# A change to a kernel

A Trainium2 kernel in raw Bass for eight cores. Each change is traced through the code before it is run; then its result is given, and at the end why.

## The inputs

From the reference program:

~~~python
kernel_name = 'mk_macaron_d1_jaxref_1024_bc037f'
def setup_inputs(seed: int = 0):
    np.random.seed(seed)
    _w = jnp.asarray
    def _L0_attn_setup():
        import jax, jax.numpy as jnp
        import numpy as np
        B, N, D = (4, 4096, 1024)
        H, F = (16, 256)
        HD = D // H
        EPS_ATTN = 1e-08
        EPS_LN = 1e-05
        def _layernorm(x, gamma, beta):
            mu = jnp.mean(x, axis=-1, keepdims=True)
            var = jnp.var(x, axis=-1, keepdims=True)
            return (x - mu) * jax.lax.rsqrt(var + EPS_LN) * gamma + beta
        key = jax.random.key(seed)
        ks = jax.random.split(key, 10)
        def kaiming(k, shape):
            fan_in = shape[1]
            return jax.random.normal(k, shape, jnp.float32) * jnp.sqrt(2.0 / fan_in)
        pm = jax.random.normal(ks[0], (H, HD, F), jnp.float32)
        return {'x': jax.random.normal(ks[1], (B, N, D), jnp.float32), 'proj': pm, 'w_qkv': kaiming(ks[2], (3 * D, D)), 'w_out': kaiming(ks[3], (D, D)), 'b_out': jnp.zeros((D,), jnp.float32), 'gamma': jnp.ones((D,), jnp.float32), 'beta': jnp.zeros((D,), jnp.float32), 'w1': kaiming(ks[4], (4 * D, D)), 'b1': jnp.zeros((4 * D,), jnp.float32), 'w2': kaiming(ks[5], (D, 4 * D)), 'b2': jnp.zeros((D,), jnp.float32)}
    _L0_attn_in = _L0_attn_setup()
    def _L0_ffn_setup():
        import jax, jax.numpy as jnp
        import numpy as np
        B, T, C = (2, 2048, 1024)
        E, F = (8, 1024)
        FS = 2048
        TOP_K = 2
        key = jax.random.key(seed)
        ks = jax.random.split(key, 6)
        s = lambda *d: 1.0 / np.sqrt(d[-1])
        return {'hidden_tensor': jax.random.normal(ks[0], (B, T, C), jnp.float32), 'w_router': jax.random.normal(ks[1], (E, C), jnp.float32) * s(C), 'w1_stack': jax.random.normal(ks[2], (E, F, C), jnp.float32) * s(C), 'w2_stack': jax.random.normal(ks[3], (E, C, F), jnp.float32) * s(F), 'ws1': jax.random.normal(ks[4], (FS, C), jnp.float32) * s(C), 'ws2': jax.random.normal(ks[5], (C, FS), jnp.float32) * s(FS)}
    _L0_ffn_in = _L0_ffn_setup()
    _d = {
        "L0_attn_x": _L0_attn_in["x"],
        "L0_attn_proj": _L0_attn_in["proj"],
        "L0_attn_w_qkv": _L0_attn_in["w_qkv"],
        "L0_attn_w_out": _L0_attn_in["w_out"],
        "L0_attn_b_out": _L0_attn_in["b_out"],
        "L0_attn_gamma": _L0_attn_in["gamma"],
        "L0_attn_beta": _L0_attn_in["beta"],
        "L0_attn_w1": _L0_attn_in["w1"],
        "L0_attn_b1": _L0_attn_in["b1"],
        "L0_attn_w2": _L0_attn_in["w2"],
        "L0_attn_b2": _L0_attn_in["b2"],
        "L0_ffn_w_router": _L0_ffn_in["w_router"],
        "L0_ffn_w1_stack": _L0_ffn_in["w1_stack"],
        "L0_ffn_w2_stack": _L0_ffn_in["w2_stack"],
        "L0_ffn_ws1": _L0_ffn_in["ws1"],
        "L0_ffn_ws2": _L0_ffn_in["ws2"],
    }
    _x0 = _d["L0_attn_x"]
    _d["L0_attn_x"] = jax.random.normal(jax.random.fold_in(jax.random.key(seed), 1), (8, 2048, 1024), dtype=_x0.dtype)
    del _x0
    return _d
~~~

## The kernel

This version passes the check below. Parts that the changes do not touch are left out, as marked.

~~~python
import numpy as np
import concourse.bass as bass
import concourse.mybir as mybir
from contextlib import ExitStack
from concourse.bass_utils import run_bass_kernel_spmd
# ... lines 6 to 11 stand in the diff
NCORES = 8
D = 1024
T = 2048
NCH = 8
# ... lines 16 to 22 left out
SLOTS = 39 * 128
# ... lines 24 to 33 left out
    def up(self, name, key, by=1):
        self.now[name] = self.now.get(name, 0) + by
        self.table[name, key] = self.now[name]
        return self.sem(name), by
    def at(self, name, key):
        if self.known is None:
            return self.sem(name), 1
        return self.sem(name), self.known[name, key]
# ... lines 42 to 63 left out
    for _ in range(2):
# ... lines 65 to 68 left out
def build_once(nc, stack, tables):
# ... lines 70 to 78 left out
    d_w1all = nc.dram_tensor("w1all", [NE, D, D], F32, kind="ExternalInput").ap()
    d_w2all = nc.dram_tensor("w2all", [NE, D, D], F32, kind="ExternalInput").ap()
    d_brow = nc.dram_tensor("brow", [128, 512], F32, kind="ExternalInput").ap()
    d_tri = nc.dram_tensor("tri", [128, 256], F32, kind="ExternalInput").ap()
    d_rk = nc.dram_tensor("rk", [128, 576], F32, kind="ExternalInput").ap()
    d_b1c = nc.dram_tensor("b1c", [128, 32], F32, kind="ExternalInput").ap()
    d_gb = nc.dram_tensor("gb", [128, 2 * D], F32, kind="ExternalInput").ap()
    d_idf = nc.dram_tensor("idf", [128, 128], F32, kind="ExternalInput").ap()
    d_csts = nc.dram_tensor("csts", [128, 8], F32, kind="ExternalInput").ap()
    d_out = nc.dram_tensor("o", [T, D], F32, kind="ExternalOutput").ap()
    d_x1 = nc.dram_tensor("x1s", [T, D], F32).ap()
# ... lines 90 to 97 stand in the diff
    yT = nc.alloc_sbuf_tensor("yT", [128, NCH, T], BF16)
    P = nc.alloc_sbuf_tensor("P", [128, 65536], U8)
    Q = nc.alloc_sbuf_tensor("Q", [128, 65536], U8)
    W = nc.alloc_sbuf_tensor("W", [128, 32768], U8)
    pb, qb, wb = nc.lookup_mloc(P).addr, nc.lookup_mloc(Q).addr, nc.lookup_mloc(W).addr
    yb = nc.lookup_mloc(yT).addr
    at_ = nc.alloc_sbuf_tensor_at
    whole = at_("whole", [128, qb - pb + 65536], U8, offset=pb)
    ro = (0, qb - pb)
# ... lines 107 to 129 stand in the diff
    wv = at_("wvs", [128, 8, D], BF16, offset=pb + 32768)
    vv = at_("vv", [128, 8, NTILE, 2, 65], BF16, offset=qb)
    att = [at_(f"att{p}", [128, T], BF16, offset=qb + 4160 * p) for p in range(8)]
# ... lines 133 to 135 left out
    pst = [at_(f"pst{i}", [128, 256], BF16, offset=sa + 2048 + 512 * i) for i in range(2)]
# ... lines 137 to 139 left out
    kf = [at_(f"kf{i}", [128, 4, 512], BF16, offset=wb + 4096 * i) for i in range(3)]
# ... lines 141 to 147 left out
    x1t = [at_(f"x1t{i}", [128, D], F32, offset=qb + 32768 + 4096 * i) for i in range(3)]
    n3 = [at_(f"n3_{i}", [128, D], BF16, offset=qb + 45056 + 2048 * i) for i in range(2)]
    xn4 = [at_(f"xn4_{i}", [128, D], F32, offset=qb + 49152 + 4096 * i) for i in range(2)]
    xTf4 = at_("xTf4", [128, 8, 128], F32, offset=qb + 57344)
    id32 = nc.alloc_sbuf_tensor("id32", [128, 128], F32)
    idbf = nc.alloc_sbuf_tensor("idbf", [128, 128], BF16)
    tri = nc.alloc_sbuf_tensor("tri_s", [128, 256], BF16)
    rk = nc.alloc_sbuf_tensor("rk_s", [128, 576], F32)
    wr = nc.alloc_sbuf_tensor("wr", [128, 8, 8], F32)
    b1s = nc.alloc_sbuf_tensor("b1s", [128, 32], F32)
    cst = nc.alloc_sbuf_tensor("cst", [128, 8], F32)
    gam = nc.alloc_sbuf_tensor("gam", [128, 2 * D], BF16)
    bias4 = nc.alloc_sbuf_tensor("bias4", [128, 512], BF16)
# ... lines 161 to 165 left out
    wk = nc.alloc_sbuf_tensor("wk", [128, 16, 8], F32)
    oh = [nc.alloc_sbuf_tensor(f"oh{i}", [128, 16, 8], F32) for i in range(2)]
    mm_ = nc.alloc_sbuf_tensor("msum", [128, 16, 8], BF16)
    ct = [nc.alloc_sbuf_tensor(f"ct{i}", [128, 16, 8], F32) for i in range(2)]
    mx = [nc.alloc_sbuf_tensor(f"mx{i}", [128, 16], F32) for i in range(2)]
    tx = nc.alloc_sbuf_tensor("tx", [128, 16], F32)
    gt = [nc.alloc_sbuf_tensor(f"gt{i}", [128, 16], F32) for i in range(2)]
    tb = nc.alloc_sbuf_tensor("tb", [128, 8, 16], F32)
    te = nc.alloc_sbuf_tensor("te", [128, 8], F32)
    ti = nc.alloc_sbuf_tensor("ti", [128, 8], F32)
# ... lines 176 to 186 stand in the diff
    ts = lambda t: slice(t * TAU, (t + 1) * TAU)
    cs = lambda c: slice(c * 128, (c + 1) * 128)
    hs = lambda h: slice(h * 512, (h + 1) * 512)
    NORMS = [("L0", b) for b in range(4)] + [("L1", b) for b in range(4)] + [("L2", j) for j in range(16)]
    NORMS += [(tag, j) for j in range(16) for tag in ("L3", "L4")]
    norm_no = {key: n for n, key in enumerate(NORMS)}
    def applied(tag, i):
        if tag == "L0":
            return "xn", (0, 4 * i + 3)
        if tag == "L1":
            return "L1_y", 4 * i + 3
        return ("xn", (1, i)) if tag == "L4" else ("n_in", (tag, i))
    def bank(pe, key):
        ps = R.take(key)
# ... lines 201 to 203 left out
    as_bf = lambda ps: ps[:, 0:512].bitcast(BF16)
    tile8 = lambda ap: ap.rearrange("p (c m) -> p c m", m=128)
    def tensor(pe):
# ... lines 207 to 213 stand in the diff
        def router(F, j):
            pe.wait_ge(*at("xT", (F, j)))
            src = xTf4 if F else xTf0[j % 2]
            for c in range(NCH):
                mm = pe.matmul(PK[0][:, 8 * j:8 * j + 8], src[:, c, :], wr[:, c, :], start=(c == 0), stop=(c == 7))
            mm.then_inc(*up("R_mm", (F, j)))
        def turn(tag, j, src):
            ps = bank(pe, ("T", tag, j))
            pe.wait_ge(*at(f"{tag}_y", j))
            for c in range(NCH):
                mm = pe.transpose(as_bf(ps)[:, cs(c)], src[:, cs(c)], idbf[:])
            mm.then_inc(*up("T_mm", ("T", tag, j)))
# ... lines 226 to 237 left out
        def fill(F, b):
            if b == 0:
                pe.wait_ge(*at("ws1_in", (F, 1)))
            for g in range(8):
# ... lines 242 to 249 left out
                if g == 0:
                    pe.wait_ge(*at("yT", ("T32", F, 4 * b + 3 if F == 0 or b < 3 else 14)))
                if g == 0 and F == 1 and b == 3:
                    pe.wait_ge(*at("yT", ("T32", 1, 15)))
                for half in range(2):
                    fc = 2 * g + half
                    for kk in range(NCH):
# ... lines 257 to 262 stand in the diff
                pe.wait_ge(*at("ws2_in", (F, 1)))
            for q in range(4):
                ps = bank(pe, ("f2", F, b, q))
                for fc in range(16):
                    if q == 0 and fc % 2 == 0:
                        pe.wait_ge(*at("sq", (F, b, fc // 2)))
                    for half in range(2):
# ... lines 270 to 291 stand in the diff
                if p == 0:
                    pe.wait_ge(*at("eadr", F))
                sorted_pass(F, p)
        def values(j):
# ... lines 296 to 300 left out
            for kk in range(NCH):
                for half in range(2):
                    mm = pe.matmul(ps[:, hs(half)], yT[:, kk, cs(j)], wv[:, kk, hs(half)],
                                   start=(kk == 0), stop=(kk == 7))
            mm.then_inc(*up("v_mm", j))
        def project(i, t):
            ps = bank(pe, ("proj", i, t))
            for side, p in ((0, i), (1, i - 1)):
                if 0 <= p < 8:
                    if side == 0 and t == 0:
                        pe.wait_ge(*at(f"wqk_in{p % 3}", p))
                    for kk in range(NCH):
                        mm = pe.matmul(ps[:, hs(side)], wqk[p % 3][:, kk, cs(1 - side)], yT[:, kk, ts(t)],
                                       start=(kk == 0), stop=(kk == 7))
            mm.then_inc(*up("proj_mm", (i, t)))
        def feature(i, t):
            n = 4 * i + t
            pe.wait_ge(*at("kq", (i, t)))
            if i < 8:
                if t == 0:
                    pe.wait_ge(*at(f"pbd_in{i % 2}", i))
                for g in range(2):
                    ps = bank(pe, ("f", n, g))
                    for u in range(2):
                        mm = pe.matmul(ps[:, hs(u)], kq[n % 2][:, 0, cs(2 * g + u)], pbd[i % 2][:],
                                       start=True, stop=True)
                    mm.then_inc(*up("f_mm", (n, g)))
            if i > 0:
                if t == 0:
                    pe.wait_ge(*at(f"pst_in{(i - 1) % 2}", i - 1))
                for g in range(2):
                    ps = bank(pe, ("f", n, 2 + g))
                    for u in range(2):
                        mm = pe.matmul(ps[:, hs(u)], pst[(i - 1) % 2][64 * u:64 * u + 64, cs(g)],
                                       kq[n % 2][64 * u:64 * u + 64, 1, :], start=True, stop=True)
                    mm.then_inc(*up("f_mm", (n, 2 + g)))
        def collect(i, t):
            n = 4 * i + t
            if i > 0:
# ... lines 340 to 343 left out
                for u in range(2):
                    for g in range(2):
                        if u == 0:
                            pe.wait_ge(*at("feat", (n, 2 + g)))
                        mm = pe.matmul(ps[:, hs(u)], kvst[p % 2][:, 2 * u + g, :], qf[n % 3][:, 2 * g + u, :],
                                       start=(g == 0), stop=(g == 1))
                mm.then_inc(*up("num_mm", n))
            if i < 8:
# ... lines 352 to 356 left out
                for q in range(4):
                    if q % 2 == 0:
                        pe.wait_ge(*at("feat", (n, q // 2)))
                    for fc in range(4):
                        mm = pe.matmul(PK[i % 2][:, 65 * fc:65 * fc + 65], kf[n % 3][:, q, cs(fc)],
# ... lines 362 to 371 left out
        def residual(ps, j, row):
            for c in range(NCH):
                pe.matmul(ps[:, cs(c)], yT[:, c, cs(j)], idbf[:], start=False, stop=False)
            for half in range(2):
                o = 64 * row + 32 * half
                mm = pe.matmul(ps[:, hs(half)], tri[o:o + 2, 128:256], bias4[o:o + 2, :],
# ... lines 378 to 394 left out
        def mlp():
            for t in range(4):
                for g in range(16):
# ... lines 398 to 405 left out
                    for half in range(2):
                        for kk in range(NCH):
                            mm = pe.matmul(ps[:, hs(half)], mw1[g // 2 % 4][:, kk, cs(2 * (g % 2) + half)],
# ... lines 409 to 442 left out
    def vector(v):
# ... lines 444 to 454 left out
        def to_x32(F, j):
# ... lines 456 to 462 left out
            dst = xTf4 if F else xTf0[j % 2]
# ... lines 464 to 472 left out
            v.tensor_tensor(wk[:], lg[:], bc8(mx[r][:]), ALU.is_ge).then_inc(*up("route", ("wk", (F, r, 0))))
            v.wait_ge(*at("route", ("wk", (F, r, 0))))
            v.tensor_tensor(wk[:], wk[:], be8(desc), ALU.mult).then_inc(*up("route", ("wk", (F, r, 1))))
# ... lines 476 to 478 left out
            v.tensor_tensor(oh[r][:], wk[:], bc8(tx[:]), ALU.is_equal).then_inc(*up("route", ("oh", (F, r))))
# ... lines 480 to 482 left out
            v.tensor_copy(lg[:].rearrange("p a b -> p (a b)"), PK[0][:, 0:128]).then_inc(*up("route", ("lg", (F, 0))))
            v.wait_ge(*at("route", ("lg", (F, 0))))
            choose(F, 0)
            v.scalar_tensor_tensor(lg[:], oh[0][:], -1e30, lg[:], ALU.mult, ALU.add).then_inc(*up("route", ("lg", (F, 1))))
# ... lines 487 to 491 left out
            v.tensor_scalar_add(tx[:], gt[1][:], 1.0).then_inc(*up("route", ("gd", (F, 0))))
# ... lines 493 to 495 left out
            v.tensor_scalar_mul(gt[0][:], gt[0][:], 0.5).then_inc(*up("route", ("gd", (F, 2))))
            v.wait_ge(*at("route", ("gd", (F, 2))))
            v.tensor_tensor(gt[1][:], gt[1][:], gt[0][:], ALU.mult).then_inc(*up("route", ("gd", (F, 3))))
        def places(F):
# ... lines 500 to 502 left out
            v.tensor_copy(ct[0][:], tot).then_inc(*up("route", ("ct", (F, 0))))
# ... lines 504 to 507 left out
                v.tensor_tensor(b[:, w:16, :], a[:, w:16, :], a[:, 0:16 - w, :], ALU.add).then_inc(*up("route", ("ct", (F, s + 1))))
# ... lines 509 to 512 left out
            v.tensor_tensor(ct[1][:], cum[:], tot, ALU.subtract).then_inc(*up("route", ("ct", (F, 5))))
# ... lines 514 to 519 left out
            v.reduce_sum(ti[:], tb[:, :, 0:8], axis=AXX).then_inc(*up("route", ("ti", F)))
            v.wait_ge(*at("route", ("ti", F)))
            v.tensor_tensor(bs[:], ti[:], te[:], ALU.subtract).then_inc(*up("route", ("bs", (F, 0))))
            v.wait_ge(*at("route", ("ct", (F, 5))))
            v.tensor_tensor(ct[0][:], ct[1][:], ps[:, 0:128].rearrange("p (a b) -> p a b", b=8), ALU.add).then_inc(
# ... lines 525 to 527 left out
            v.scalar_tensor_tensor(ct[0][:], be8(bs[:]), 128.0, ct[0][:], ALU.mult, ALU.add).then_inc(
                *up("route", ("ct", (F, 7))))
            v.wait_ge(*at("route", ("ct", (F, 7))))
            for r in range(2):
                v.tensor_tensor(wk[:], ct[0][:], oh[r][:], ALU.mult).then_inc(*up("route", ("wk", (F, 2 + r, 0))))
                v.wait_ge(*at("route", ("wk", (F, 2 + r, 0))))
# ... lines 534 to 539 stand in the diff
            v.reduce_sum(tf[:], tq[:], axis=AXX).then_inc(*up("route", ("tq", (F, 1))))
            v.wait_ge(*at("route", ("tq", (F, 1))))
            v.tensor_scalar(tf[:], tf[:], 7.0, 8192.0, ALU.min, ALU.mult).then_inc(*up("route", ("tq", (F, 2))))
            v.wait_ge(*at("route", ("tq", (F, 2))))
            if F:
                v.wait_ge(*at("p_mm", (0, 3, 19)))
            v.tensor_copy(eadr[:], tf[:]).then_inc(*up("eadr", F))
# ... lines 547 to 559 stand in the diff
                v.tensor_tensor(hT[:, 2 * g:2 * g + 2, :], r, r, ALU.mult).then_inc(*up("sq", (F, b, g)))
                if b == 0 and (F, g) in ((0, 4), (1, 7)):
                    places(F)
# ... lines 563 to 566 left out
            for q in range(4):
                j = 4 * b + q
                k = ("f2", F, b, q)
                v.wait_ge(*at("f2_mm", (F, b, q)))
                v.wait_ge(*at(f"xq{j % 2}", ("load", F, j)))
# ... lines 572 to 584 stand in the diff
                buf = gb[j % 6][k] if part else ga[j % 8][k]
                v.wait_ge(*at(f"gat{'b' if part else 'a'}{(j % 6 if part else j % 8)}", (F, j)))
                if k:
                    v.wait_ge(*at("com", (F, part, j, 0)))
                elif part:
# ... lines 590 to 592 left out
                v.scalar_tensor_tensor(x, buf[:], gt[k][:, j:j + 1], x, ALU.mult, ALU.add).then_inc(
# ... lines 594 to 616 left out
        def heads():
            def collect(n):
# ... lines 619 to 627 left out
                if i < 8 and t == 3:
# ... lines 629 to 632 left out
                    st = kvst[i % 2]
# ... lines 634 to 637 left out
            def feature(n):
                i, t = divmod(n, 4)
                for q in range(4):
# ... lines 641 to 644 left out
                    dst = kf[n % 3][:, 2 * q:2 * q + 2, :] if q < 2 else qf[n % 3][:, 2 * q - 4:2 * q - 2, :]
# ... lines 646 to 670 left out
        def mlp():
            for j in range(16):
                if j and j % 4 == 0:
                    to_x32(1, j - 1)
                v.wait_ge(*at("mo_mm", j))
# ... lines 676 to 678 left out
                x = x1t[j % 3]
                affine("L3", j, n3[j % 2])
                v.wait_ge(*at(f"x1t{j % 3}", ("load", j)))
                v.wait_ge(*at("L3_y", j))
# ... lines 683 to 690 stand in the diff
        ffn(0)
        heads()
# ... lines 693 to 695 left out
    def scalar(a):
        def norm(key, src, dst, k):
            a.wait_ge(*at("nmr", key))
            b = norm_no[key] % 2
            return a.activation(dst, src, AF.Identity, bias=nmr[b][:, k:k + 1], scale=rsd[b][:, k:k + 1])
        def to_y(key, j, bf):
            if bf:
                a.wait_ge(*at("T_mm", key))
            else:
                a.wait_ge(*at("xT", key[1:]))
            ps = R.get(key)
            a.copy(yT[:, :, cs(j)], tile8(as_bf(ps)) if bf else tile8(ps[:])).then_inc(*up(*R.free(key, "yT", key)))
# ... lines 708 to 717 stand in the diff
            for j in range(4 * b, 4 * b + 4):
                if b:
                    a.wait_ge(*at("T_mm", ("T", "L1", j - 4)))
                else:
                    a.wait_ge(*at("p_mm", (0, 3, 19)))
                norm(("L1", b), X[0][j][:], xn1[j % 4][:], j % 4).then_inc(*up("L1_y", j))
# ... lines 724 to 727 left out
        def fill(F, b):
            for g in range(8):
                k = ("f1", F, b, g)
                if b == 0 and g == 5 and F == 1:
                    to_y(("T32", 1, 15), 15, False)
# ... lines 733 to 740 stand in the diff
                    chosen(1)
# ... lines 742 to 755 stand in the diff
                                 AF.Relu).then_inc(*up(*R.free(k, "pr", (F, p, u))))
                else:
                    if u >= 3:
                        a.wait_ge(*at(f"pst{u % 3}", (F, p, u - 3)))
                    a.copy(ob[u % 3][:].rearrange("p a b -> p (a b)")[:, 0:m], R.get(k)[:, 0:m]).then_inc(
# ... lines 761 to 765 left out
        def values(j):
# ... lines 767 to 769 left out
            a.copy(vv[:, :, j, :, 0:64], R.get(("v", j))[:].rearrange("p (a b c) -> p a b c", b=2, c=64)).then_inc(
                *up(*R.free(("v", j), "v", j)))
        def heads():
            for n in range(37):
                i, t = divmod(n, 4)
                if n < 36:
# ... lines 776 to 779 left out
                    lo, hi = (0 if i < 8 else 1), (2 if i else 1)
# ... lines 781 to 854 left out
    def gpsimd(g):
# ... lines 856 to 870 left out
        def narrow(n):
            if n < 4:
                src, dst = kp(d_w1all[8 + n] if n < 2 else d_w2all[6 + n]), k1024(d_sb[n])
            else:
                p, e = divmod(n - 4, 8)
                src, dst = kp((d_w1all if p < 2 else d_w2all)[e][:, hs(p % 2)]), k512(d_wb[p, e])
            g.dma_start(out=dst, in_=src).then_inc(*up("narrow", "all", 16))
        def shared_1(F):
            for i in range(2):
                g.dma_start(out=ws1[F][:, :, i * D:i * D + D],
                            in_=k1024(d_sb[i]) if F else kp(d_w1all[8 + i])).then_inc(*up("ws1_in", (F, i), 16))
        def shared_2(F):
            for i in range(2):
                g.dma_start(out=ws2[F][:, 8 * i:8 * i + 8, :],
                            in_=k1024(d_sb[2 + i]) if F else kp(d_w2all[8 + i])).then_inc(*up("ws2_in", (F, i), 16))
        def experts(F, p, lo, hi):
            src = d_w1all if p < 2 else d_w2all
            for e in range(lo, hi):
                dst = whole[:, ro[F] + 8192 * e:ro[F] + 8192 * e + 8192].bitcast(BF16)
                g.dma_start(out=k512(dst), in_=k512(d_wb[p, e]) if F else kp(src[e][:, hs(p % 2)])).then_inc(
# ... lines 891 to 913 stand in the diff
            dst = d_o[p - 2][256 * u:256 * u + 128 * m, :].rearrange("(t p) c -> p t c", p=128)
            g.dma_start(out=dst, in_=ob[u % 3][:, 0:m, :]).then_inc(*up(f"pst{u % 3}", (F, p, u), 16))
        def stored(F, p):
            for k in range(3):
                g.wait_ge(*at(f"pst{k}", (F, p, 19 - (19 - k) % 3)))
        def fetch(F, part, j):
# ... lines 920 to 923 left out
            for k in range(2):
                g.indirect_dma_start(
                    out=bufs[k][:], out_offset=None, in_=d_o[part],
# ... lines 927 to 941 stand in the diff
            stored(F, 2)
            g.wait_ge(*at("f2_mm", (F, 3, 3)))
# ... lines 944 to 952 left out
        def pair_q(p):
            g.dma_start(out=pst[p % 2][:], in_=d_pst[p]).then_inc(*up(f"pst_in{p % 2}", p, 16))
# ... lines 955 to 957 left out
        def mlp_2(q):
            g.dma_start(out=mw2[q][:], in_=kp(d_w2T[1024 * q:1024 * q + 1024, :])).then_inc(*up("mw2_in", q, 16))
# ... lines 960 to 977 stand in the diff
                fetch(0, 1, j)
            if b == 0:
# ... lines 980 to 1017 left out
        for t in range(4):
# ... lines 1019 to 1027 left out
            for j in range(4 * t, 4 * t + 4):
                if j == 15:
                    g.wait_ge(*at("mo_mm", 15))
                    shared_2(1)
# ... lines 1032 to 1034 left out
        for k in range(2):
            g.wait_ge(*at(f"xnst{k}", (1, 14 + k)))
        g.wait_ge(*at("R_mm", (1, 15)))
        for k in range(13, 16):
            g.wait_ge(*at(f"x1t{k % 3}", ("store", k)))
        ffn(1)
# ... lines 1041 to 1068 stand in the diff
            sp.wait_ge(*at("xq_add", (F, j)))
            sp.dma_start(out=d_xp[cs(j), :], in_=xq[j % 2][:]).then_inc(*up(f"xq{j % 2}", ("store", F, j), 16))
        def fill(F, b):
            load(F, 4 * b)
            load(F, 4 * b + 1)
            for q in range(4):
# ... lines 1075 to 1115 stand in the diff
            sp.dma_start(out=d_x1[cs(j), :], in_=X[0][j][:]).then_inc(*up("x1_out", j, 16))
        def reload(j):
            if j < 3:
                sp.wait_ge(*at("o_mm", 15))
            else:
                sp.wait_ge(*at("xn", (1, j - 3)))
                sp.wait_ge(*at(f"x1t{j % 3}", ("store", j - 3)))
            sp.dma_start(out=x1t[j % 3][:], in_=d_x1[cs(j), :]).then_inc(*up(f"x1t{j % 3}", ("load", j), 16))
        for j in range(3):
            reload(j)
        for j in range(16):
            sp.wait_ge(*at("x2", j))
            sp.dma_start(out=d_x2[cs(j), :], in_=x1t[j % 3][:]).then_inc(*up(f"x1t{j % 3}", ("store", j), 16))
# ... lines 1129 to 1142 left out
def _host_prep(inputs):
# ... lines 1144 to 1176 left out
    w1all = np.concatenate([w1sT, ws1T[:, 0:D][None], ws1T[:, D:2 * D][None]], axis=0)
    w2all = np.concatenate([w2sT, ws2T[0:D, :][None], ws2T[D:2 * D, :][None]], axis=0)
    csts = np.zeros((128, 8), f32)
    csts[:, 0] = EPS_LN
# ... lines 1181 to 1186 stand in the diff
    tri[:, 0:128] = np.triu(np.ones((128, 128), f32), 1)
    rk = np.zeros((128, 576), f32)
    rk[:, 0:8] = 8 - np.arange(8)
    rk[:, 64:128] = np.tril(np.ones((8, 8), f32)).reshape(1, 64)
    rk[:, 128:256] = np.tile(128.0 * np.arange(16), 8)
    rk[:, 256:576] = np.repeat(np.arange(40), 8)
# ... lines 1193 to 1217 left out
~~~

## The check

Each version is built for the chip and then run in the instruction-level simulator with its race detector on. The run must end, and the outputs must be finite and agree with the reference within bounds. A version can fail by a data race, a semaphore race, a deadlock, NaN or inf, wrong values, a read of memory that it has not written, or a refusal by the build. The simulator fills memory that was never written with NaN and refuses most reads of bytes that still belong to an earlier tile. The race detector takes semaphore waits and drains, with what follows from them, as order. Queue order serves between TensorE's matmuls and transposes, except in the row-tile case below; on another engine it does not order a compute instruction's write after an earlier compute instruction's read, whatever the distance. It also counts as data races, when nothing orders them, two engines on one PSUM bank and 32-partition quadrant, reads included; two matmuls from different row tiles of one tiling mode into one bank and quadrant; and two Pool instructions in which different Q7 cores both read or both write the same 16 partitions, the cores being counted from each operand's start partition. A wait on an engine's compute instruction covers its earlier compute instructions. Most reads of SBUF or PSUM bytes last written under another tensor's name are refused, padding included.

## Change 1, to the kernel above

~~~diff
--- before.py
+++ after.py
@@ -6,6 +6,7 @@
 F32 = mybir.dt.float32
 BF16 = mybir.dt.bfloat16
 U8 = mybir.dt.uint8
+I32 = mybir.dt.int32
 AF = mybir.ActivationFunctionType
 ALU = mybir.AluOpType
 AXX = mybir.AxisListType.X
@@ -90,8 +91,9 @@
     d_x2 = nc.dram_tensor("x2s", [T, D], F32).ap()
     d_xp = nc.dram_tensor("xps", [T, D], F32).ap()
     d_xn = nc.dram_tensor("xns", [T, D], BF16).ap()
-    d_xs = nc.dram_tensor("xss", [SLOTS, D], BF16).ap()
-    d_h = nc.dram_tensor("hss", [SLOTS, D], BF16).ap()
+    d_map = nc.dram_tensor("maps", [SLOTS, 1], I32).ap()
+    d_xs = nc.dram_tensor("xss", [39, 128, D], BF16).ap()
+    d_h = nc.dram_tensor("hss", [39, 128, D], BF16).ap()
     d_wb = nc.dram_tensor("wbs", [4, 8, 128, 4096], BF16).ap()
     d_sb = nc.dram_tensor("sbs", [4, 128, 8192], BF16).ap()
     d_o = [nc.dram_tensor(f"os{i}", [SLOTS, 512], F32).ap() for i in range(2)]
@@ -107,23 +109,22 @@
     wa = pb
     rb = (pb, qb)
     sb = (qb, pb)
-    xr = [[at_(f"xr{F}_{i}", [128, D], BF16, offset=rb[F] + 49152 + 2048 * i) for i in range(8)] for F in range(2)]
     ws1 = [at_(f"ws1_{F}", [128, 8, 2 * D], BF16, offset=sb[F]) for F in range(2)]
     ws2 = [at_(f"ws2_{F}", [128, 16, D], BF16, offset=sb[F] + 32768) for F in range(2)]
     X = [[at_(f"X{F}_{j}", [128, D], F32, offset=sb[F] + 4096 * j) for j in range(NTILE)] for F in range(2)]
     X0 = [at_(f"X0_{j}", [128, D], F32, offset=pb + 4096 * j) for j in range(NTILE)]
     hT = at_("hT", [128, 16, TAU], BF16, offset=wb)
-    hb = [at_(f"hb{i}", [128, 2, 512], BF16, offset=wb + 4096 + 2048 * i) for i in range(3)]
-    ob = [at_(f"ob{i}", [128, 2, 512], F32, offset=wb + 4096 + 4096 * i) for i in range(3)]
+    hq = [at_(f"hq{i}", [128, 2, 512], BF16, offset=wb + 4096 + 2048 * i) for i in range(3)]
+    ob = [at_(f"ob{i}", [128, 2, 512], F32, offset=wb + 4096 * i) for i in range(3)]
+    xg = [at_(f"xg{i}", [128, D], BF16, offset=wb + (28672, 30720, 12288, 14336)[i]) for i in range(4)]
+    xp = [at_(f"xp{i}", [128, 2, D], BF16, offset=wb + (20480, 24576, 0)[i]) for i in range(3)]
+    st = [at_(f"st{i}", [128, 2, D], BF16, offset=wb + (28672, 20480, 24576, 12288)[i]) for i in range(4)]
     rl = [at_(f"rl{i}", [128, 2, TAU], BF16, offset=wb + 16384 + 2048 * i) for i in range(2)]
     xq = [at_(f"xq{i}", [128, D], F32, offset=wb + 20480 + 4096 * i) for i in range(2)]
-    xt = [at_(f"xt{i}", [128, 8, 128], BF16, offset=wb + (28672 if i < 2 else 16384) + 2048 * i) for i in range(6)]
     ga = [[at_(f"ga{i}_{k}", [128, 512], F32, offset=yb + 4096 * i + 2048 * k) for k in range(2)] for i in range(8)]
     gb = [[at_(f"gb{i}_{k}", [128, 512], F32, offset=wb + 4096 * i + 2048 * k) for k in range(2)] for i in range(6)]
-    xn0 = [at_(f"xn0_{i}", [128, D], F32, offset=wb + 4096 * i) for i in range(4)]
     xTf0 = [at_(f"xTf0_{i}", [128, 8, 128], F32, offset=wb + 16384 + 4096 * i) for i in range(2)]
     xn1 = [at_(f"xn1_{i}", [128, D], BF16, offset=wb + 24576 + 2048 * i) for i in range(4)]
-    zero = at_("zero", [128, D], BF16, offset=wb + 24576)
     b32 = at_("b32", [128, 512], F32, offset=wb + 28672)
     blo = at_("blo", [128, 512], BF16, offset=wb + 30720)
     wqk = [at_(f"wqk{i}", [128, 8, 256], BF16, offset=pb + 4096 * i) for i in range(3)]
@@ -176,11 +177,15 @@
     bs = nc.alloc_sbuf_tensor("bs", [128, 8], F32)
     tq = nc.alloc_sbuf_tensor("tq", [1, 40, 8], F32)
     tf = nc.alloc_sbuf_tensor("tf", [1, 40], F32)
-    eadr = nc.alloc_sbuf_tensor("eadr", [1, 40], mybir.dt.int32)
-    pos = [nc.alloc_sbuf_tensor(f"pos{i}", [128, 16], mybir.dt.int32) for i in range(2)]
+    eadr = nc.alloc_sbuf_tensor("eadr", [1, 40], I32)
+    pos = [nc.alloc_sbuf_tensor(f"pos{i}", [128, 16], I32) for i in range(2)]
+    mpos = [nc.alloc_sbuf_tensor(f"mpos{i}", [128, 16], I32) for i in range(2)]
+    hi, lo = (nc.alloc_sbuf_tensor(n, [128, 16], I32) for n in ("hi", "lo"))
+    tid = nc.alloc_sbuf_tensor("tid", [128, 16], I32)
+    smap = nc.alloc_sbuf_tensor("smap", [128, 39], I32)
     PS = [nc.alloc_psum_tensor(f"PS{i}", [128, 1024], F32) for i in range(3)]
     PK = [nc.alloc_psum_tensor(f"PK{i}", [128, 512], F32) for i in range(2)]
-    C_EPS, C_NEG1, C_EPSA = 0, 1, 2
+    C_EPS, C_NEG1, C_EPSA, C_P = 0, 1, 2, 7
     C = Counts(nc, stack, tables and tables[0])
     R = Ring(PS, tables and tables[1])
     up, at = C.up, C.at
@@ -207,7 +212,7 @@
         def turn32(F, j):
             ps = bank(pe, ("T32", F, j))
             pe.wait_ge(*at("xn", (F, j)))
-            src = xn4[j % 2] if F else xn0[j % 4]
+            src = xn4[j % 2] if F else X0[j]
             for c in range(NCH):
                 mm = pe.transpose(ps[:, cs(c)], src[:, cs(c)], id32[:])
             mm.then_inc(*up("T_mm", ("T32", F, j)))
@@ -257,6 +262,8 @@
                         mm = pe.matmul(ps[:, hs(half)], ws1[F][:, kk, cs(fc)], yT[:, kk, ts(b)],
                                        start=(kk == 0), stop=(kk == 7))
                 mm.then_inc(*up("f1_mm", (F, b, g)))
+                if g == 0 and 1 <= b <= 2:
+                    turn_h(F, b - 1, 19)
             if b == 0 and F == 1:
                 prefix(1)
             if b == 0:
@@ -270,22 +277,49 @@
                         mm = pe.matmul(ps[:, hs(half)], hT[:, fc, cs(q)], ws2[F][:, fc, hs(half)],
                                        start=(fc == 0), stop=(fc == 15))
                 mm.then_inc(*up("f2_mm", (F, b, q)))
+        def turn_x(F, i):
+            pe.wait_ge(*at(f"xg_in{i % 4}", (F, i)))
+            if i:
+                pe.wait_ge(*at("xtc", (F, i - 1)))
+            for c in range(NCH):
+                mm = pe.transpose(as_bf(PK[0])[:, cs(c)], xg[i % 4][:, cs(c)], idbf[:])
+            mm.then_inc(*up("xt_mm", (F, i)))
+        def turn_h(F, p, u):
+            pe.wait_ge(*at("ps", (F, p, u)))
+            if u:
+                pe.wait_ge(*at("ph", (F, p, u - 1)))
+            elif p:
+                pe.wait_ge(*at("ph", (F, 0, 19)))
+            for half in range(2 if u < 19 else 1):
+                for c in range(4):
+                    mm = pe.transpose(as_bf(PK[1])[:, cs(4 * half + c)], rl[u % 2][:, half, cs(c)], idbf[:])
+            mm.then_inc(*up("ht_mm", (F, p, u)))
         def sorted_pass(F, p):
+            if p == 0:
+                turn_x(F, 0)
             pe.wait_ge(*at("ring_in", (F, p, 7)))
             for u in range(20):
                 ps = bank(pe, ("p", F, p, u))
+                src = xp[u % 3] if p == 0 else st[u % 4]
                 for half in range(2 if u < 19 else 1):
                     i = 2 * u + half
-                    pe.wait_ge(*at(f"xt_in{i % 6}", (F, p, i)))
+                    if p == 0:
+                        if i < 38:
+                            turn_x(F, i + 1)
+                        pe.wait_ge(*at("xtc", (F, i)))
+                    elif half == 0:
+                        pe.wait_ge(*at(f"st_in{u % 4}", (F, p, u)))
                     pe.reg_load(r_tile, eadr[0:1, i:i + 1])
                     for kk in range(8):
                         r = r_adr[kk % 2]
                         pe.reg_add(r, r_tile, wa + ro[F] + 1024 * kk)
                         v = bass.RuntimeValue.of_register_unchecked(
                             r, min_val=wa + ro[F], max_val=wa + ro[F] + 64512, guaranteed_mod_val=0, out_of_modulus=32)
-                        mm = pe.matmul(ps[:, hs(half)], xt[i % 6][:, kk, :], whole[:, bass.ds(v - wa, 1024)].bitcast(BF16),
+                        mm = pe.matmul(ps[:, hs(half)], src[:, half, cs(kk)], whole[:, bass.ds(v - wa, 1024)].bitcast(BF16),
                                        start=(kk == 0), stop=(kk == 7))
                 mm.then_inc(*up("p_mm", (F, p, u)))
+                if u and p < 2:
+                    turn_h(F, p, u - 1)
         def ffn(F):
             for p in range(4):
                 fill(F, p)
@@ -534,6 +568,12 @@
                 v.reduce_sum(tx[:], wk[:], axis=AXX).then_inc(*up("route", ("tx", (F, 2 + r))))
                 v.wait_ge(*at("route", ("tx", (F, 2 + r))))
                 v.tensor_copy(pos[r][:], tx[:]).then_inc(*up("pos", (F, r)))
+                v.wait_ge(*at("pos", (F, r)))
+                v.tensor_single_scalar(hi[:], pos[r][:], 7, ALU.arith_shift_right).then_inc(*up("route", ("hi", (F, r))))
+                v.tensor_single_scalar(lo[:], pos[r][:], 127, ALU.bitwise_and).then_inc(*up("route", ("lo", (F, r))))
+                v.wait_ge(*at("route", ("lo", (F, r))))
+                v.scalar_tensor_tensor(mpos[r][:], lo[:], 39.0, hi[:], ALU.mult, ALU.add).then_inc(*up("mpos", (F, r)))
+                v.wait_ge(*at("mpos", (F, r)))
             v.tensor_tensor(tq[:], iota, ti[0:1, :].unsqueeze(1).to_broadcast([1, 40, 8]), ALU.is_ge).then_inc(
                 *up("route", ("tq", (F, 0))))
             v.wait_ge(*at("route", ("tq", (F, 0))))
@@ -547,13 +587,11 @@
         def fill(F, b):
             for g in range(8):
                 v.wait_ge(*at("hr", (F, b, g)))
-                if b == 0 and g == 0:
-                    if F == 0:
-                        for j in range(12, 16):
-                            v.wait_ge(*at(f"xnst{j % 4}", (0, j)))
-                    else:
-                        v.wait_ge(*at("mo_mm", 15))
-                if b and g == 2:
+                if b == 0 and g == 0 and F == 1:
+                    v.wait_ge(*at("mo_mm", 15))
+                if b == 1 and g == 0:
+                    v.wait_ge(*at("xs_out2", (F, 17)))
+                if b and g == (0 if b == 3 else 2):
                     for k in range(3):
                         v.wait_ge(*at(f"pst{k}", (F, b - 1, 19 - (19 - k) % 3)))
                 r = rl[g % 2][:]
@@ -572,13 +610,18 @@
                 v.scalar_tensor_tensor(xq[j % 2][:], R.get(k)[:], 0.5, xq[j % 2][:], ALU.mult, ALU.add).then_inc(
                     *up(*R.free(k, "xq_add", (F, j))))
         def squares(F, p):
-            for u in range(20):
-                m = 2 if u < 19 else 1
-                v.wait_ge(*at("pr", (F, p, u)))
-                if u >= 3:
-                    v.wait_ge(*at(f"pst{u % 3}", (F, p, u - 3)))
-                r = rl[u % 2][:, 0:m, :]
-                v.tensor_tensor(hb[u % 3][:, 0:m, :], r, r, ALU.mult).then_inc(*up("ph", (F, p, u)))
+            for u in range(21):
+                if u:
+                    m = 1024 if u < 20 else 512
+                    v.wait_ge(*at("ht_mm", (F, p, u - 1)))
+                    if u >= 4:
+                        v.wait_ge(*at(f"pst{(u - 1) % 3}", (F, p, u - 4)))
+                    v.tensor_copy(hq[(u - 1) % 3][:].rearrange("p a b -> p (a b)")[:, 0:m], as_bf(PK[1])[:, 0:m]).then_inc(
+                        *up("ph", (F, p, u - 1)))
+                if u < 20:
+                    r = rl[u % 2][:, 0:2 if u < 19 else 1, :]
+                    v.wait_ge(*at("pr", (F, p, u)))
+                    v.tensor_tensor(r, r, r, ALU.mult).then_inc(*up("ps", (F, p, u)))
         def combine(F, part, j):
             x = X[F][j][:, hs(part)]
             for k in range(2):
@@ -683,8 +726,9 @@
                 v.tensor_tensor(x[:], x[:], n3[j % 2][:], ALU.add).then_inc(*up("x2", j))
                 v.wait_ge(*at("x2", j))
                 stats("L4", j, [x])
-        v.memset(zero[:], 0.0).then_inc(*up("zero", 0))
+        v.memset(smap[:], 0).then_inc(*up("zero", 0))
         v.wait_ge(*at("const_in", "all"))
+        v.tensor_scalar_add(tid[:], rk[:, 128:144], cst[:, C_P:C_P + 1]).then_inc(*up("tid", 0))
         v.tensor_tensor(blo[:], b32[:], bias4[:], ALU.subtract).then_inc(*up("blo", 0))
         ln0()
         routing(0)
@@ -708,10 +752,7 @@
         def ln0():
             for j in range(18):
                 if j < 16:
-                    if j >= 4:
-                        a.wait_ge(*at("T_mm", ("T32", 0, j - 4)))
-                        a.wait_ge(*at(f"xnst{j % 4}", (0, j - 4)))
-                    norm(("L0", j // 4), X0[j][:], xn0[j % 4][:], j % 4).then_inc(*up("xn", (0, j)))
+                    norm(("L0", j // 4), X0[j][:], X0[j][:], j % 4).then_inc(*up("xn", (0, j)))
                 if j >= 2:
                     to_y(("T32", 0, j - 2), j - 2, False)
         def ln1(b):
@@ -733,8 +774,6 @@
                 a.wait_ge(*at("f1_mm", (F, b, g)))
                 if g >= 2:
                     a.wait_ge(*at("sq", (F, b, g - 2)))
-                elif 1 <= b <= 2:
-                    a.wait_ge(*at("ph", (F, b - 1, 19)))
                 a.activation(rl[g % 2][:].rearrange("p a b -> p (a b)"), R.get(k)[:], AF.Relu).then_inc(
                     *up(*R.free(k, "hr", (F, b, g))))
                 if b == 0 and F == 1 and g == 6:
@@ -742,14 +781,29 @@
         def chosen(F):
             a.wait_ge(*at("dlog", F))
             a.activation(gt[1][:], gt[1][:], AF.Exp).then_inc(*up("ex", F))
+        def slot_rows(F, i):
+            u = i // 2
+            if i == 0:
+                for k in range(2):
+                    a.wait_ge(*at(f"xq{k}", ("store", F, 2 + k)))
+            if i >= 6 and i % 2 == 0:
+                a.wait_ge(*at(f"xs_out{u % 3}", (F, u - 3)))
+                a.wait_ge(*at("p_mm", (F, 0, u - 3)))
+            a.wait_ge(*at("xt_mm", (F, i)))
+            a.copy(xp[u % 3][:, i % 2, :], as_bf(PK[0])).then_inc(*up("xtc", (F, i)))
         def sorted_pass(F, p):
+            if p == 0:
+                slot_rows(F, 0)
             for u in range(20):
                 k = ("p", F, p, u)
                 m = 1024 if u < 19 else 512
+                if p == 0:
+                    for i in range(2 * u + 1, min(2 * u + 3, 39)):
+                        slot_rows(F, i)
                 a.wait_ge(*at("p_mm", (F, p, u)))
                 if p < 2:
                     if u >= 2:
-                        a.wait_ge(*at("ph", (F, p, u - 2)))
+                        a.wait_ge(*at("ht_mm", (F, p, u - 2)))
                     else:
                         a.wait_ge(*at("sq", (F, p, 7)))
                     a.activation(rl[u % 2][:].rearrange("p a b -> p (a b)")[:, 0:m], R.get(k)[:, 0:m],
@@ -891,23 +945,34 @@
                     *up("ring_in", (F, p, e), 16))
         def keep_xn(F, j):
             g.wait_ge(*at("xn", (F, j)))
-            k = j % 2 if F else j % 4
-            g.dma_start(out=d_xn[cs(j), :], in_=(xn4 if F else xn0)[k][:]).then_inc(*up(f"xnst{k}", (F, j), 16))
+            k = j % 2 if F else j
+            g.dma_start(out=d_xn[cs(j), :], in_=(xn4[k] if F else X0[k])[:]).then_inc(*up(f"xnst{k}", (F, j), 16))
         def scatter(F):
             for r in range(2):
-                g.wait_ge(*at("pos", (F, r)))
-            g.wait_ge(*at("blank", 0))
-            for j in range(16):
-                g.wait_ge(*at(f"xr_in{j % 8}", (F, j)))
-                for r in range(2):
+                g.wait_ge(*at("mpos", (F, r)))
+                if F == 0 and r == 0:
+                    g.wait_ge(*at("blank", 0))
+                for j in range(16):
                     g.indirect_dma_start(
-                        out=d_xs, out_offset=bass.IndirectOffsetOnAxis(ap=pos[r][:, j:j + 1], axis=0),
-                        in_=xr[F][j % 8][:], in_offset=None).then_inc(*up(f"sc{j % 8}", (F, j, r), 16))
+                        out=d_map, out_offset=bass.IndirectOffsetOnAxis(ap=mpos[r][:, j:j + 1], axis=0),
+                        in_=tid[:, j:j + 1], in_offset=None).then_inc(*up("map_out", F, 16))
+            g.wait_ge(*at("map_out", F))
+            g.dma_start(out=smap[:], in_=d_map.rearrange("(p i) o -> p (i o)", i=39)).then_inc(*up("map_in", F, 16))
+            g.wait_ge(*at("map_in", F))
+        def gather(F, i):
+            if i >= 4:
+                g.wait_ge(*at("xt_mm", (F, i - 4)))
+            elif i == 2:
+                g.wait_ge(*at("f2_mm", (F, 0, 3)))
+            g.indirect_dma_start(
+                out=xg[i % 4][:], out_offset=None, in_=d_xn,
+                in_offset=bass.IndirectOffsetOnAxis(ap=smap[:, i:i + 1], axis=0)).then_inc(
+                *up(f"xg_in{i % 4}", (F, i), 16))
         def store_h(F, p, u):
             m = 2 if u < 19 else 1
             g.wait_ge(*at("ph", (F, p, u)))
-            dst = d_h[256 * u:256 * u + 128 * m, hs(p)].rearrange("(t p) c -> p t c", p=128)
-            g.dma_start(out=dst, in_=hb[u % 3][:, 0:m, :]).then_inc(*up(f"pst{u % 3}", (F, p, u), 16))
+            dst = d_h[2 * u:2 * u + m, :, hs(p)].rearrange("t p c -> p t c")
+            g.dma_start(out=dst, in_=hq[u % 3][:, 0:m, :]).then_inc(*up(f"pst{u % 3}", (F, p, u), 16))
         def store_o(F, p, u):
             m = 2 if u < 19 else 1
             g.wait_ge(*at("po", (F, p, u)))
@@ -927,15 +992,29 @@
                     in_offset=bass.IndirectOffsetOnAxis(ap=pos[k][:, j:j + 1], axis=0)).then_inc(
                     *up(f"gat{'b' if part else 'a'}{j % n}", (F, j), 16))
         def ffn(F):
-            experts(F, 0, 0, 6)
+            for e in range(8):
+                if F == 0:
+                    for j in (2 * e, 2 * e + 1):
+                        g.wait_ge(*at("T_mm", ("T32", 0, j)))
+                        g.wait_ge(*at(f"xnst{j}", (0, j)))
+                experts(F, 0, e, e + 1)
             scatter(F)
-            for k in range(8):
-                g.wait_ge(*at(f"sc{k}", (F, 8 + k, 1)))
-            experts(F, 0, 6, 8)
-            for p in range(2):
-                for u in range(20):
-                    store_h(F, p, u)
-                experts(F, p + 1, 0, 8)
+            for i in range(4):
+                gather(F, i)
+            for u in range(20):
+                for i in (2 * u + 4, 2 * u + 5):
+                    if i < 39:
+                        gather(F, i)
+                if u:
+                    store_h(F, 0, u - 1)
+            g.wait_ge(*at("p_mm", (F, 0, 19)))
+            experts(F, 1, 0, 8)
+            store_h(F, 0, 19)
+            for u in range(19):
+                store_h(F, 1, u)
+            g.wait_ge(*at("p_mm", (F, 1, 19)))
+            experts(F, 2, 0, 8)
+            store_h(F, 1, 19)
             for u in range(20):
                 store_o(F, 2, u)
             experts(F, 3, 0, 8)
@@ -960,18 +1039,25 @@
         for dst, src in ((id32[:], d_idf), (wr[:], kp(d_wrT)), (cst[:], d_csts), (b32[:], d_brow), (bias4[:], d_brow),
                          (idbf[:], d_idf), (rk[:], d_rk), (tri[:], d_tri), (b1s[:], d_b1c), (gam[:], d_gb)):
             g.dma_start(out=dst, in_=src).then_inc(*up("const_in", "all", 16))
-        shared_1(0)
+        g.wait_ge(*at("zero", 0))
+        g.dma_start(out=d_map.rearrange("(p i) o -> p (i o)", i=39), in_=smap[:]).then_inc(*up("blank", 0, 16))
         g.wait_ge(*at("const_in", "all"))
         for b in range(4):
             scale("L0", b)
+            if b == 0:
+                shared_1(0)
+            if b == 2:
+                shared_2(0)
             for j in range(4 * b, 4 * b + 4):
                 keep_xn(0, j)
             if b == 0:
-                shared_2(0)
                 g.wait_ge(*at("blo", 0))
                 for k in range(4):
                     g.dma_start(out=bias4[32 * k + 1:32 * k + 2, :], in_=blo[32 * k:32 * k + 1, :]).then_inc(
                         *up("bias_in", k, 16))
+        for k in range(4):
+            g.wait_ge(*at("bias_in", k))
+        g.wait_ge(*at("tid", 0))
         ffn(0)
         for b in range(4):
             for j in range(4 * b, 4 * b + 4):
@@ -1041,28 +1127,15 @@
         for j in range(16):
             fetch(1, 1, j)
     def sync(sp):
-        def rows(F):
-            for k in range(2 if F else 4):
-                sp.wait_ge(*at(f"xnst{k}", (F, 14 + k if F else 12 + k)))
-            if F == 0:
-                sp.wait_ge(*at("xn", (0, 15)))
-            else:
-                sp.wait_ge(*at("R_mm", (1, 15)))
-                for k in range(13, 16):
-                    sp.wait_ge(*at(f"x1t{k % 3}", ("store", k)))
-            for j in range(16):
-                if j >= 8:
-                    sp.wait_ge(*at(f"sc{j % 8}", (F, j - 8, 1)))
-                sp.dma_start(out=xr[F][j % 8][:], in_=d_xn[cs(j), :]).then_inc(*up(f"xr_in{j % 8}", (F, j), 16))
         def load(F, j):
-            if j == 0 and F == 0:
-                sp.wait_ge(*at("blank", 0))
             if j == 0:
                 sp.wait_ge(*at("R_mm", (0, 15)) if F == 0 else at("mo_mm", 15))
             elif j >= 2:
                 sp.wait_ge(*at(f"xq{j % 2}", ("store", F, j - 2)))
             if j >= 4 and j % 4 < 2:
                 sp.wait_ge(*at("p_mm", (F, j // 4 - 1, 19)))
+            if j in (4, 5):
+                sp.wait_ge(*at(f"xs_out{j % 2}", (F, 18 + j % 2)))
             sp.dma_start(out=xq[j % 2][:], in_=(d_x2 if F else d_x)[cs(j), :]).then_inc(
                 *up(f"xq{j % 2}", ("load", F, j), 16))
         def store(F, j):
@@ -1075,41 +1148,46 @@
                 store(F, 4 * b + q)
                 if q < 2:
                     load(F, 4 * b + q + 2)
-        def tile(F, p, i):
-            if i >= 6:
-                sp.wait_ge(*at("p_mm", (F, p, (i - 6) // 2)))
-            elif p or F:
-                sp.wait_ge(*at("p_mm", (F, p - 1, 19) if p else (0, 3, 19)))
-            if i == 2:
+        def keep_slots(F, u):
+            m = 2 if u < 19 else 1
+            sp.wait_ge(*at("xtc", (F, 2 * u + m - 1)))
+            sp.dma_start(out=d_xs[2 * u:2 * u + m].rearrange("t p c -> p t c"), in_=xp[u % 3][:, 0:m, :]).then_inc(
+                *up(f"xs_out{u % 3}", (F, u), 16))
+        def pair(F, p, u):
+            m = 2 if u < 19 else 1
+            if u >= 4:
+                sp.wait_ge(*at("p_mm", (F, p, u - 4)))
+            elif u == 0:
+                sp.wait_ge(*at("p_mm", (F, p - 1, 19)))
+                for k in range(3):
+                    if p == 1:
+                        sp.wait_ge(*at(f"xs_out{k}", (F, 19 - (19 - k) % 3)))
+                    elif p == 2:
+                        sp.wait_ge(*at(f"pst{k}", (F, 1, 19 - (19 - k) % 3)))
+            elif u == 1:
                 for k in range(2):
                     sp.wait_ge(*at(f"xq{k}", ("store", F, 4 * p + 2 + k)))
-            if p == 0 and i == 0:
-                for k in range(8):
-                    sp.wait_ge(*at(f"sc{k}", (F, 8 + k, 1)))
-                sp.wait_ge(*at("bias_in", 3))
-            if p == 2 and i == 0:
-                for k in range(3):
-                    sp.wait_ge(*at(f"pst{k}", (F, 1, 19 - (19 - k) % 3)))
-            src = d_xs if p < 2 else d_h
-            sp.dma_start_transpose(out=xt[i % 6][:], in_=src[cs(i), :]).then_inc(*up(f"xt_in{i % 6}", (F, p, i), 16))
+            elif u == 3:
+                sp.wait_ge(*at("f2_mm", (F, p, 3)))
+            src = (d_xs if p < 2 else d_h)[2 * u:2 * u + m]
+            sp.dma_start(out=st[u % 4][:, 0:m, :], in_=src.rearrange("t p c -> p t c")).then_inc(
+                *up(f"st_in{u % 4}", (F, p, u), 16))
         def ffn(F):
-            rows(F)
             for p in range(4):
                 if p:
-                    tile(F, p, 0)
-                    tile(F, p, 1)
+                    pair(F, p, 0)
                 fill(F, p)
-                for i in range(2 if p else 0, 39):
-                    tile(F, p, i)
-                    if p == 3 and i == 5:
+                for u in range(1 if p else 0, 20):
+                    if p:
+                        pair(F, p, u)
+                    else:
+                        keep_slots(F, u)
+                    if p == 3 and u == 3:
                         sp.wait_ge(*at("f2_mm", (F, 3, 3)))
                         for j in range(16):
                             sp.dma_start(out=X[F][j][:], in_=d_xp[cs(j), :]).then_inc(*up(f"xs{j}", ("X", F), 16))
         for j in range(16):
             sp.dma_start(out=X0[j][:], in_=d_x[cs(j), :]).then_inc(*up(f"xs{j}", "x", 16))
-        sp.wait_ge(*at("zero", 0))
-        sp.dma_start(out=d_xs.rearrange("(i p) c -> p i c", p=128),
-                     in_=zero[:].unsqueeze(1).to_broadcast([128, 39, D])).then_inc(*up("blank", 0, 16))
         ffn(0)
         for j in range(16):
             sp.wait_ge(*at("com", (0, 1, j, 1)))
@@ -1181,6 +1259,7 @@
     csts[:, 1] = -1.0
     csts[:, 2] = EPS_ATTN
     csts[:, 3:7] = -0.5
+    csts[:, 7] = np.arange(128)
     brow = np.zeros((128, 512), f32)
     brow[0:128:32] = np.concatenate([bout, b2]).reshape(4, 512)
     tri = np.ones((128, 256), f32)
~~~

### Trace

1. The diff in order:
 - Names: `I32`, `d_map` [4992,1], `d_xs`/`d_h` as [39,128,D].
 - W buffers: `hb`, `xt`, `xn0`, `zero` go, as does `xr`, which lay in P and Q. `hq` takes 4096–10240, `ob` 0–12288, `xg` 28672, 30720, 12288, 14336, `xp` 20480, 24576, 0, `st` 28672, 20480, 24576, 12288.
 - Small tensors `mpos`, `hi`, `lo`, `tid`, `smap`.
 - TensorE: `turn32` reads X0; `turn_x` uses PK[0], `turn_h` PK[1]; the last `turn_h` of passes 0 and 1 moves into `fill`.
 - VectorE: `mpos` arithmetic, waits in `fill`, new `squares`, `smap` memset, `tid`.
 - ScalarE: in-place L0 norm, `slot_rows`, a dropped `ph` wait, `ht_mm` for rl.
 - Pool: map scatter, gathers, reordered experts and `store_h`.
 - SP: `rows` and `tile` become `keep_slots` and `pair`.
 - Host: csts column 7.

2. Is the map right? `rk[:,128:144]` is 128·j and column 7 is p, so `tid[p,j]` = 128j+p. `mpos` = lo·39+hi, and `smap` reads row p·39+i, so `smap[p,i]` names the token of slot 128i+p. For slot 300: lo 44, hi 2, row 1718 = 44·39+2. The largest value, 4991, is exact in fp32. Slots without a token hold 0 from the blank store; in F=1 they hold an old token number, a valid row whose result no `pos` fetches.

3. Order around the map. Memset, `zero`, blank store, `blank` wait, scatter. The 32 scatters share `map_out`, but the wait is for the full count, 512 in F=0 and 1024 in F=1, so nothing partial can meet it. `map_in` is waited for before the first gather. Vector waits for `mpos` before hi and lo are rewritten for r=1; the wait on lo covers hi, which is earlier on the same engine.

4. L0 in place. `norm` waits for `nmr`, then rewrites X0[j]; TensorE and the casting Pool DMA wait for `xn`. Expert e overwrites X0 tiles 2e and 2e+1 at pb+8192e; Pool first waits for `T_mm` and `xnst{j}` of both. The cast is issued from Pool, as the Trainium skill's DMA page requires. The removed `xnst` wait in Vector's fill guarded xn0 over hT; those bytes are unused before F=0 now. The removed blank wait guarded `zero`, which no longer exists.

5. First gathers. xg0 and xg1 cover b32 and blo in F=0; Pool has waited for `blo` and all four `bias_in`. Gather 2 writes 12288, inside hT, after `f2_mm (F,0,3)`. For F=1, `mpos` follows Vector's `mo_mm 15`; the W users of lines 141–147 are not printed.

6. Is PK[0] free at `turn_x(F,0)`? The router logits are there, but TensorE waits for `eadr`, and Vector's logits copy precedes that. Afterwards `turn_x(i)` waits for `xtc(i-1)`, so ScalarE's read of the bank has ended. PK[0] and PK[1] are separate 2 KiB banks. The 8×128 bf16 outputs fill 2048 bytes in even unit-step runs, the form the skill's PSUM page says lands correctly for narrow transposes.

7. Pass 0 by hand. u=0: TensorE does turn 1, matmul 0, turn 2, matmul 1; ScalarE does rows 0, 1, 2, then waits for `p_mm 0`. At u=2 ScalarE reaches row 6, which reuses xp0 after `xs_out0 (F,0)` and `p_mm 0`, both finished independently. Pool issues gathers 4 and 5 before `store_h 0`, and 2u+4, 2u+5 before `store_h(u-1)`. That store needs TensorE through trip u, hence only gather 2u+2. The last trip turns nothing after tile 38. No cycle.

8. `turn_h` and squares. Vector writes ph(u-1) after `ht_mm(u-1)`; TensorE's next turn waits for it. Is Vector's order circular? At u it copies u-1 before squaring u; `turn_h(u-1)` needs only `ps(u-1)`, `ph(u-2)` and the matmuls of trip u. ScalarE's relu u waits for `ht_mm(u-2)`, which follows matmul u-1. It closes. For u=19 the turn follows f1 group 0 of the next fill; Pool's `experts` comes before `store_h 19` and waits only for `p_mm 19`.

9. The removed `ph` wait on rl. In fill 1, group 0 writes rl[0], last read by `turn_h 18`, earlier on TensorE than f1 group 0. Group 1 writes rl[1], read by `turn_h 19`, which stands between f1 groups 0 and 1. The `f1_mm` waits cover both.

10. hT against neighbours. Group g writes 2048g onward. b=1 group 0 waits for `xs_out2 (F,17)`, the last xp2 trip; TensorE's reads precede `hr`. Groups 2 onward meet hq after the pst waits. At b=3 ob begins at 0, so the wait moves to group 0. xg2, xg3 and st3 at 12288 were read by TensorE before `f1_mm`.

11. st and xq. `pair` u=0 waits for the previous `p_mm 19`; u=1 waits for both xq stores, which also serves u=2; u=3 waits for `f2_mm (F,p,3)`; later trips wait for `p_mm(u-4)`. Loads 4 and 5 wait for `xs_out0 (F,18)` and `xs_out1 (F,19)`, whose remainders by 3 are 0 and 1. Pass 1 waits for all xs_out, pass 2 for all pst of pass 1. Pass 2's u=0 waits for pst 19, which needs only f1 group 0 of fill 2, not xq, so SP's pause is not circular.

12. Data layout. hq column c·128+m on partition p is feature 512·pass+128c+p of row m; d_h keeps that, and `cs(kk)` with kk = 4·pass+c reads it. xp is the same with eight chunks.

13. Space. The large buffers take 196608 of about 212,800 bytes, leaving about 16,200. Printed small tensors before the change: 9120 for id32 through bias4, 3712 for wk through ti, 1760 for bs through pos, total 14592. The new ones add 128+128+64+156 = 476, leaving about 1,100 for lines 161–165, which are left out. The total cannot be formed. The semaphore total cannot be formed either; the net addition is roughly nine.

14. Forecast: no printed line yields a fault. The riskiest access is ScalarE's rl write without its old `ph` wait, closed by `a.wait_ge(*at("f1_mm", (F, b, g)))` with the turn placed after group 0. The remaining doubt is unseen space and the unseen W buffers. A pass is expected.

Verdict before the run: it passes the check (chance of passing: 73 in 100).

### Result

The version failed with a semaphore race.

~~~text
SemaphoreRace: Pool (I-20435) waits for semaphore $154 bias_in >= 16, which can be met by Pool (I-20382) (incremented it to 16) and also by Pool (I-20385) (incremented it to 64): on hardware the wait may pass after either.
~~~

## Trying a fix

Pool's wait for `bias_in` >= 16 can be met by two of the DMAs that raise it. The four copies into `bias4` all use `up("bias_in", k, 16)` on one semaphore, so the table holds 16, 32, 48 and 64 for k = 0 to 3. They are issued with no wait between them and may finish in any order: the copy counted as reaching 64 can supply the first 16. Change 1 set this off by adding, before `ffn(0)`, a loop over `g.wait_ge(*at("bias_in", k))`, where only the count for k = 3 was awaited before, in SP's `tile` and by TensorE before `out_proj()`. A repair can wait only for the full 64, which needs all four. One wait suffices, whereas four semaphores would cost three more. `map_out` is already awaited only at its full count, and `xnst{j}` is one semaphore per tile in the first phase.

~~~diff
--- before.py
+++ after.py
@@ -1056,6 +1056,5 @@
                     g.dma_start(out=bias4[32 * k + 1:32 * k + 2, :], in_=blo[32 * k:32 * k + 1, :]).then_inc(
                         *up("bias_in", k, 16))
-        for k in range(4):
-            g.wait_ge(*at("bias_in", k))
+        g.wait_ge(*at("bias_in", 3))
         g.wait_ge(*at("tid", 0))
         ffn(0)
~~~

The count 64 cannot be reached until all four copies have landed, so none of them can race with the wait. It still stands before the gathers that overwrite `blo` and `b32`, and it needs nothing from `ffn(0)`, so no deadlock arises. No space or semaphore is added. The risk left is a second fault that the first message hid, in the slot pipeline or against a left-out user of W; the printed orders found closed outweigh it. Chance of passing: 76 in 100.

The patched version passed the check.

The run confirms that the loop's partial waits were the only fault the check reports; the patched version was not run on a chip. The patch keeps the wait for 64 with which the loop already ended, so the program's order before `ffn(0)` stays as it was. It takes away three redundant waits, for 16, 32 and 48, of which the message names the first, and gives up no overlap and no part of the change. Since the order is the same with and without them, the patch only quiets the check.

## Why change 1 failed

The message applies this rule: a wait not already met by increments ordered before it races with a DMA's increment that it did not count when that increment is ordered neither after the wait nor after the increments that the wait counted. The Trainium skill's DMA page gives the reason: transfers sharing a semaphore can fill a partial count before the intended one has landed.

On a chip the failing version appears safe: the loop's last wait still precedes the gathers that overwrite `b32` and `blo`, and nothing between the waits relies on a partial count.

The trace in hindsight. Step 5 stopped short: "Pool has waited for `blo` and all four `bias_in`." That is true, since the loop ends with the wait for the full count, and it does free the bytes of `b32` and `blo`. The step used the loop only for that and never asked which increment could meet its first wait.

Step 3 had applied just this test to `map_out`, "nothing partial can meet it", and rightly closed it at 512 and 1024.

Step 1 listed neither the new `bias_in` loop nor the removed SP wait, so the pair was never compared. Step 14 then ranked the `rl` write as the riskiest access and claimed that no printed line yields a fault; that claim is false. The patched version differs only in that loop and passed, so the `rl` write, the unseen space and the unseen W buffers held no fault that the check reports. The byte sums of step 13 hold on recount: 14592 and 476, leaving about 1,100.

To carry over. When a change moves or adds waits on a semaphore that several in-flight DMAs share, write out the count that each wait asks for. Then, where the increments ordered before the wait do not already meet it, look at each increment that the wait does not count: it must be ordered after the wait or after the increments that the wait counts, or the wait can be met by more than one of the transfers.
